# A change to a kernel

A Trainium2 kernel in Tile for eight cores. Each change is traced through the code before it is run; then its result is given, and at the end why.

## The inputs

From the reference program:

~~~python
kernel_name = 'mk_cond_seq_d2_seqx_r2_c563f6'
~~~

The reference program's inputs, by name, type and shape, before any split over the cores:

~~~text
x: bfloat16 [8, 512, 512]
cond_2048: bfloat16 [8, 1024]
mask_BxSx1_fk1: bfloat16 [8, 512, 1]
mask_BxS_ff1: bfloat16 [8, 512]
L0_cond_ln_w: bfloat16 [512]
L0_cond_ln_b: bfloat16 [512]
L0_cond_Wq: bfloat16 [512, 512]
L0_cond_bq: bfloat16 [512]
L0_cond_Wk: bfloat16 [512, 512]
L0_cond_bk: bfloat16 [512]
L0_cond_Wv: bfloat16 [512, 512]
L0_cond_bv: bfloat16 [512]
L0_cond_W_emb: bfloat16 [1024, 1024]
L0_cond_b_emb: bfloat16 [1024]
L0_cond_ln2_w: bfloat16 [512]
L0_cond_ln2_b: bfloat16 [512]
L0_cond_W_out: bfloat16 [512, 512]
L0_cond_b_out: bfloat16 [512]
L1_cond_norm_w: bfloat16 [512]
L1_cond_norm_b: bfloat16 [512]
L1_cond_q_w: bfloat16 [512, 512]
L1_cond_q_b: bfloat16 [512]
L1_cond_k_w: bfloat16 [512, 512]
L1_cond_k_b: bfloat16 [512]
L1_cond_v_w: bfloat16 [512, 512]
L1_cond_v_b: bfloat16 [512]
L1_cond_emb_w: bfloat16 [1024, 1024]
L1_cond_emb_b: bfloat16 [1024]
L1_cond_sb_norm_w: bfloat16 [512]
L1_cond_sb_norm_b: bfloat16 [512]
L1_cond_out_w: bfloat16 [512, 512]
L1_cond_out_b: bfloat16 [512]
~~~

## The kernel

This version passes the check below.

~~~python
from concourse import bass, mybir
from concourse.libnrt import PhysicalAddress, get_dma_mask_from_physical, logical_to_physical_core_id
BF = mybir.dt.bfloat16
F32 = mybir.dt.float32
ALU = mybir.AluOpType
ACTF = mybir.ActivationFunctionType
AX = mybir.AxisListType
P = 128
T = 512
D = 512
NT = 4
EPS = 1e-5
def input_shard_spec():
    b = ("core_a", "core_b", "hbm")
    return {
        "x": (b, None, None),
        "cond_2048": (b, None),
        "mask_BxSx1_fk1": (b, None, None),
        "mask_BxS_ff1": (b, None),
    }
SAFE_LO, SAFE_HI = 1e-30, 1e30
SAFE_SCORE2 = 3600.0
def kernel(tc, ins, outs):
    nc = tc.nc
    out = outs[0]
    V, S, G, PE = nc.vector, nc.scalar, nc.gpsimd, nc.tensor
    branch_engines = [mybir.EngineType.PE, mybir.EngineType.DVE, mybir.EngineType.Activation]
    import contextlib
    with contextlib.ExitStack() as ctx:
        cst = ctx.enter_context(tc.sbuf_pool(name="cst", bufs=1))
        wp = ctx.enter_context(tc.sbuf_pool(name="wp", bufs=1))
        act = ctx.enter_context(tc.sbuf_pool(name="act", bufs=1))
        rot = ctx.enter_context(tc.sbuf_pool(name="rot", bufs=2))
        fbk = ctx.enter_context(tc.sbuf_pool(name="fbk", bufs=1))
        psA = ctx.enter_context(tc.psum_pool(name="psA", bufs=2))
        psB = ctx.enter_context(tc.psum_pool(name="psB", bufs=4))
        def bank(dt=F32):
            if dt == F32:
                return psB.tile([P, 512], F32, name="bk", tag="bk")
            return psB.tile([P, 1024], BF, name="bkh", tag="bk")
        x_sb = act.tile([P, NT, D], BF, name="x_sb")
        xd = ins["x"][0].rearrange("(t p) d -> p t d", p=P)
        for t in range(NT):
            nc.sync.dma_start(out=x_sb[:, t, :], in_=xd[:, t, :])
        where = {}
        def load_rows(rows, names, eng, pos):
            p0 = 0
            for name in names:
                v = ins[name]
                if name == "mask_BxSx1_fk1":
                    v = v[0].rearrange("s o -> (s o)")
                elif len(v.shape) == 2:
                    v = v[0]
                r = v.shape[0] // P
                eng.dma_start(out=rows[p0:p0 + r, :], in_=v.rearrange("(r p) -> r p", p=P))
                where[name] = (pos + p0, r)
                p0 += r
            return p0
        rowsA = cst.tile([16, P], BF, name="rowsA")
        rowsB = cst.tile([64, P], BF, name="rowsB")
        NA = load_rows(rowsA, ["L0_cond_ln_w", "L0_cond_ln_b", "mask_BxSx1_fk1", "L0_cond_bq"], nc.scalar, 0)
        def load_w(name, eng, pieces=2, tag=None):
            w = wp.tile([P, 4, D], BF, name="w_" + name, tag=tag or name)
            src = ins[name].rearrange("(c p) d -> p c d", p=P)
            step = 4 // pieces
            for i in range(pieces):
                eng.dma_start(out=w[:, i * step:(i + 1) * step, :], in_=src[:, i * step:(i + 1) * step, :])
            return w
        def load_bc(ap, name, eng):
            t_ = cst.tile([P, D], BF, name=name)
            eng.dma_start(out=t_[:], in_=ap.to_broadcast([P, D]))
            return t_
        wk0 = load_w("L0_cond_Wk", nc.sync)
        m0bc = load_bc(ins["mask_BxSx1_fk1"].rearrange("o s q -> o (s q)"), "m0bc", nc.sync)
        wv0 = load_w("L0_cond_Wv", nc.sync, 1)
        bv0 = load_bc(ins["L0_cond_bv"].rearrange("(o d) -> o d", o=1), "bv0", nc.sync)
        wq0 = load_w("L0_cond_Wq", nc.sync, 1)
        bo0 = load_bc(ins["L0_cond_b_out"].rearrange("(o d) -> o d", o=1), "bo0", nc.sync)
        m1bc = load_bc(ins["mask_BxS_ff1"][:, :], "m1bc", nc.sync)
        bv1 = load_bc(ins["L1_cond_v_b"].rearrange("(o d) -> o d", o=1), "bv1", nc.sync)
        NB = load_rows(rowsB, ["mask_BxS_ff1", "cond_2048", "L0_cond_ln2_w", "L0_cond_ln2_b", "L0_cond_b_emb",
                               "L1_cond_norm_w", "L1_cond_norm_b", "L1_cond_q_b", "L1_cond_k_b",
                               "L1_cond_sb_norm_w", "L1_cond_sb_norm_b", "L1_cond_emb_b"], nc.sync, NA)
        def load_emb(name, eng):
            w = wp.tile([P, 8, 2 * D], BF, name="we_" + name, tag="we")
            src = ins[name].rearrange("(c p) d -> p c d", p=P)
            for i in range(4):
                eng.dma_start(out=w[:, 2 * i:2 * i + 2, :], in_=src[:, 2 * i:2 * i + 2, :])
            return w
        we0 = load_emb("L0_cond_W_emb", nc.sync)
        wo0 = load_w("L0_cond_W_out", nc.sync, 1)
        bq0r = cst.tile([1, D], BF, name="bq0r")
        nc.sync.dma_start(out=bq0r[:], in_=ins["L0_cond_bq"].rearrange("(o d) -> o d", o=1))
        wv1 = load_w("L1_cond_v_w", nc.sync, 1)
        wq1 = load_w("L1_cond_q_w", nc.sync, 1)
        wk1 = load_w("L1_cond_k_w", nc.sync, 1)
        bo1 = load_bc(ins["L1_cond_out_b"].rearrange("(o d) -> o d", o=1), "bo1", nc.sync)
        we1 = load_emb("L1_cond_emb_w", nc.sync)
        wo1 = load_w("L1_cond_out_w", nc.sync, 1, "L0_cond_Wk")
        region1 = tc.manual_schedule(engines={mybir.EngineType.PE, mybir.EngineType.Activation, mybir.EngineType.DVE,
                                              mybir.EngineType.Pool})
        ctx1 = contextlib.ExitStack()
        ctx1.enter_context(region1)
        warm = cst.tile([P, D], BF, name="warm")
        V.memset(warm[:], 0.0)
        mhalf = cst.tile([P, NT], F32, name="mhalf")
        V.memset(mhalf[:], -0.5)
        ones1 = cst.tile([1, P], BF, name="ones1")
        V.memset(ones1[:], 1.0)
        onesc = cst.tile([P, 1], BF, name="onesc")
        V.memset(onesc[:], 1.0)
        mean = cst.tile([P, P], BF, name="mean")
        V.memset(mean[:], 1.0 / P)
        tiny = cst.tile([P, 1], F32, name="tiny")
        S.activation(out=tiny[:], in_=mhalf[:, 0:1], func=ACTF.Exp)
        ident = cst.tile([P, P], BF, name="ident")
        G.memset(ident[:], 1.0)
        G.affine_select(out=ident[:], in_=ident[:], compare_op=ALU.is_equal, fill=0.0, base=0,
                        pattern=[[-1, P]], channel_multiplier=1)
        pair = cst.tile([P, 2], BF, name="pair")
        G.memset(pair[:], 0.0)
        for hh in range(2):
            G.memset(pair[64 * hh:64 * hh + 64, hh:hh + 1], 1.0)
        heads = cst.tile([P, 4], BF, name="heads")
        G.memset(heads[:], 0.0)
        for h in range(4):
            G.memset(heads[32 * h:32 * h + 32, h:h + 1], 1.0)
        att_bd = cst.tile([P, 4, P], BF, name="att_bd")
        V.memset(att_bd[:], 0.0)
        qM = act.tile([P, 4, 4, T], BF, name="qM")
        V.memset(qM[:, 0, :, :], 0.0)
        def keep_busy(n):
            wps = bank()
            for i in range(n):
                PE.matmul(wps[:], lhsT=warm[:, :P], rhs=warm[:], start=True, stop=True)
        keep_busy(13)
        colA = cst.tile([P, NA], F32, name="colA")
        colB = cst.tile([P, NB], F32, name="colB")
        def columns(rows, n, col):
            colp = bank(BF)
            PE.transpose(colp[:, :n], rows[:n, :], ident[:n, :n])
            S.activation(out=col[:], in_=colp[:, :n], func=ACTF.Copy)
        def cvs(name):
            a, r = where[name]
            return colA[:, a:a + r] if a < NA else colB[:, a - NA:a - NA + r]
        def cv(name, c):
            return cvs(name)[:, c:c + 1]
        class Norm:
            def __init__(self, src, z, tag, zsrc=None, chunks=1):
                self.src, self.z, self.tag, self.chunks = src, z, tag, chunks
                self.zsrc = src if zsrc is None else zsrc
                self.st = rot.tile([P, chunks, 6], F32, name="stt", tag="stt" + tag)
                join(self)
            def moments(self):
                for k in range(self.chunks):
                    self.chunk(k)
            def chunk(self, k):
                w = D // self.chunks
                V.bn_stats(out=self.st[:, k, :], in_=self.src[:, k * w:(k + 1) * w])
            def gathered(self):
                V.bn_aggr(out=self.mv, in_=self.st[:])
            def apply(self):
                V.tensor_scalar(out=self.z, in0=self.zsrc, scalar1=self.mv[:, 0:1], scalar2=self.rs, op0=ALU.subtract, op1=ALU.mult)
        def join(*norms):
            n, tag = len(norms), norms[0].tag
            mv = rot.tile([P, n, 2], F32, name="mv", tag="mv%d" % n + tag)
            rs = rot.tile([P, n], F32, name="rs", tag="rs%d" % n + tag)
            for i, n_ in enumerate(norms):
                n_.all_mv, n_.all_rs = mv, rs
                n_.mv, n_.rs = mv[:, i, :], rs[:, i:i + 1]
        def rstd(norm):
            V.tensor_scalar(out=norm.all_rs[:], in0=norm.all_mv[:, :, 1], scalar1=EPS, scalar2=None, op0=ALU.add)
            G.tensor_tensor(out=norm.all_rs[:], in0=norm.all_rs[:], in1=mhalf[:, :norm.all_rs.shape[1]], op=ALU.pow)
        def stats(*norms):
            join(*norms)
            for f in (Norm.moments, Norm.gathered):
                for n_ in norms:
                    f(n_)
            rstd(norms[0])
        def turned(z, tiles):
            wd = P * len(tiles)
            tps = [bank(BF), bank(BF)]
            for i, t in enumerate(tiles):
                for c in range(4):
                    o = (c % 2) * wd + i * P
                    PE.transpose(tps[c // 2][:, o:o + P], z[:, t, c * P:(c + 1) * P], ident[:])
            return tps
        def transposed(z, w, b, dst, tiles, only_act=False):
            wd = P * len(tiles)
            n0 = tiles[0] * P
            tps = turned(z, tiles)
            for c in (0, 2, 1, 3):
                src = tps[c // 2][:, (c % 2) * wd:(c % 2 + 1) * wd]
                d = dst[:, c, n0:n0 + wd]
                if c < 2 and not only_act:
                    V.tensor_scalar(out=d, in0=src, scalar1=w(c), scalar2=b(c), op0=ALU.mult, op1=ALU.add)
                else:
                    S.activation(out=d, in_=src, func=ACTF.Identity, scale=w(c), bias=b(c))
        def mask_weight(mbc, name, tag):
            mm = cst.tile([P, 1], F32, name="mm" + tag)
            V.tensor_reduce(out=mm[:], in_=mbc[:], axis=AX.X, op=ALU.max)
            em = cst.tile([P, NT], F32, name="em" + tag)
            V.tensor_scalar(out=em[:], in0=cvs(name), scalar1=mm[:], scalar2=1e6, op0=ALU.subtract, op1=ALU.mult)
            emb = cst.tile([P, NT], BF, name="embb" + tag)
            S.activation(out=emb[:], in_=em[:], func=ACTF.Exp)
            emv = cst.tile([P, NT], F32, name="emv" + tag)
            V.tensor_tensor(out=emv[:], in0=emb[:], in1=cvs(name), op=ALU.mult)
            return mm, emb, emv
        def value_bias(bv, emv, tag):
            bvm = act.tile([P, NT, D], BF, name="bvm" + tag, tag="bvm" + tag)
            for t in range(NT):
                G.tensor_tensor(out=bvm[:, t, :], in0=bv[:], in1=emv[:, t:t + 1].to_broadcast([P, D]), op=ALU.mult)
            return bvm
        def all_true(good, n, total, tag):
            rows = good.shape[0]
            fp = bank()
            PE.matmul(fp[0:1, :n], lhsT=onesc[:rows, :], rhs=good, start=True, stop=True)
            cnt = cst.tile([1, 1], F32, name="cnt" + tag)
            V.tensor_reduce(out=cnt[:], in_=fp[0:1, :n], axis=AX.X, op=ALU.add)
            flag = cst.tile([1, 1], mybir.dt.int32, name="flag" + tag)
            V.tensor_scalar(out=flag[:], in0=cnt[:], scalar1=total - 0.5, scalar2=None, op0=ALU.is_lt)
            return flag
        def unsafe(flag, label, engines=branch_engines):
            return tc.If(nc.values_load(flag[0:1, 0:1], engines=engines, min_val=0, max_val=1), label=label, preferred_fallthrough_block=False)
        def with_bias(src, bo, tag):
            xb = act.tile([P, NT - 1, D], BF, name="xb" + tag, tag="xb")
            for t in range(NT - 1):
                G.tensor_tensor(out=xb[:, t, :], in0=src[:, t, :], in1=bo[:], op=ALU.add)
            return xb
        z0 = act.tile([P, NT, D], BF, name="z0", tag="z")
        xnT = act.tile([P, 4, T], BF, name="xnT", tag="xnT")
        ek = act.tile([P, NT, D], BF, name="ek", tag="e1")
        vv = act.tile([P, NT, D], BF, name="vv", tag="e3")
        eqT = act.tile([P, 4, T], BF, name="eqT", tag="e2")
        sums = cst.tile([P, 36], F32, name="sums")
        rec = cst.tile([P, 36], F32, name="rec")
        y0 = act.tile([P, NT, D], BF, name="y0", tag="e4")
        lnw, lnb = (lambda c: cv("L0_cond_ln_w", c)), (lambda c: cv("L0_cond_ln_b", c))
        def key(t):
            kp = bank()
            for c in range(4):
                PE.matmul(kp[:], lhsT=xnT[:, c, t * P:(t + 1) * P], rhs=wk0[:, c, :], start=(c == 0), stop=(c == 3))
            S.activation(out=ek[:, t, :], in_=kp[:], func=ACTF.Exp)
        def query(j):
            qp = bank()
            for c in range(4):
                PE.matmul(qp[:], lhsT=wq0[:, c, j * P:(j + 1) * P], rhs=xnT[:, c, :], start=(c == 0), stop=(c == 3))
            S.activation(out=eqT[:, j, :], in_=qp[:], func=ACTF.Exp, bias=cv("L0_cond_bq", j))
        def value0(t):
            vp = bank()
            for c in range(4):
                PE.matmul(vp[:], lhsT=xnT[:, c, t * P:(t + 1) * P], rhs=wv0[:, c, :], start=(c == 0), stop=(c == 3))
            V.scalar_tensor_tensor(out=vv[:, t, :], in0=vp[:], scalar=emv0[:, t:t + 1], in1=bvm0[:, t, :], op0=ALU.mult, op1=ALU.add)
        n0 = [Norm(x_sb[:, t, :], z0[:, t, :], "a%d" % t) for t in range(NT)]
        join(n0[0], n0[1])
        join(n0[2], n0[3])
        n0[0].moments()
        n0[1].moments()
        n0[0].gathered()
        n0[1].gathered()
        rstd(n0[0])
        n0[2].moments()
        n0[0].apply()
        n0[1].apply()
        n0[3].moments()
        n0[2].gathered()
        n0[3].gathered()
        rstd(n0[2])
        columns(rowsA, NA, colA)
        transposed(z0, lnw, lnb, xnT, [0, 1])
        n0[2].apply()
        n0[3].apply()
        keep_busy(1)
        key(0)
        transposed(z0, lnw, lnb, xnT, [2, 3])
        mm0, em0, emv0 = mask_weight(m0bc, "mask_BxSx1_fk1", "0")
        bvm0 = value_bias(bv0, emv0, "0")
        V.memset(qM[:, 3, :, :], 0.0)
        key(1)
        key(2)
        key(3)
        for j in (1, 2):
            G.memset(qM[:, j, :, :], 0.0)
        value0(0)
        value0(1)
        sp = bank()
        for j in range(4):
            for t in range(NT):
                PE.matmul(sp[:, j:j + 1], lhsT=ek[:, t, j * P:(j + 1) * P], rhs=em0[:, t:t + 1], start=(t == 0), stop=(t == 3))
        V.tensor_copy(out=sums[:, 0:4], in_=sp[:, 0:4])
        V.reciprocal(out=rec[:, 0:4], in_=sums[:, 0:4])
        value0(2)
        value0(3)
        query(0)
        columns(rowsB, NB, colB)
        mm1, em1, emv1 = mask_weight(m1bc, "mask_BxS_ff1", "1")
        bvm1 = value_bias(bv1, emv1, "1")
        sig = cst.tile([P, 8], F32, name="sig")
        S.activation(out=sig[:], in_=cvs("cond_2048"), func=ACTF.Tanh, scale=0.5)
        V.tensor_scalar(out=sig[:], in0=sig[:], scalar1=1.0, scalar2=0.5, op0=ALU.add, op1=ALU.mult)
        silb = cst.tile([P, 8], BF, name="silb")
        V.tensor_tensor(out=silb[:], in0=sig[:], in1=cvs("cond_2048"), op=ALU.mult)
        query(1)
        def mix_k():
            ap_ = bank()
            for j in range(4):
                for t in range(NT):
                    PE.matmul(ap_[:, j * P:(j + 1) * P], lhsT=ek[:, t, j * P:(j + 1) * P], rhs=vv[:, t, j * P:(j + 1) * P],
                              start=(t == 0), stop=(t == 3))
            ap3 = ap_[:].rearrange("p (j l) -> p j l", j=4)
            for hh in range(2):
                sl = slice(64 * hh, 64 * hh + 64)
                V.tensor_tensor(out=att_bd[sl, :, sl], in0=ap3[sl, :, sl],
                                in1=rec[sl, 0:4].unsqueeze(2).to_broadcast([64, 4, 64]), op=ALU.mult)
        def mixed(t):
            yp = bank()
            for j in range(4):
                PE.matmul(yp[:, j * P:(j + 1) * P], lhsT=eqT[:, j, t * P:(t + 1) * P], rhs=att_bd[:, j, :], start=True, stop=True)
            V.tensor_tensor(out=y0[:, t, :].rearrange("p (h d) -> p h d", h=8), in0=yp[:].rearrange("p (h d) -> p h d", h=8),
                            in1=rec[:, 4 + 8 * t:12 + 8 * t].unsqueeze(2).to_broadcast([P, 8, 64]), op=ALU.mult)
        mix_k()
        query(2)
        query(3)
        va = act.tile([P, NT, 16, 33], BF, name="va")
        for t in range(NT):
            G.tensor_copy(out=va[:, t, :, 32:33], in_=em1[:, t:t + 1].unsqueeze(2).to_broadcast([P, 16, 1]))
        keep_busy(2)
        sq_ = bank()
        for j in range(4):
            for t in range(NT):
                o = t * 8 + 2 * j
                PE.matmul(sq_[:, o:o + 2], lhsT=eqT[:, j, t * P:(t + 1) * P], rhs=pair[:], start=True, stop=True)
        V.tensor_copy(out=sums[:, 4:36], in_=sq_[:, 0:32])
        good = cst.tile([P, 36], BF, name="good")
        low = cst.tile([P, 36], BF, name="low")
        V.reciprocal(out=rec[:, 4:36], in_=sums[:, 4:36])
        V.tensor_scalar(out=low[:], in0=sums[:], scalar1=SAFE_LO, scalar2=None, op0=ALU.is_gt)
        V.scalar_tensor_tensor(out=good[:], in0=sums[:], scalar=SAFE_HI, in1=low[:], op0=ALU.is_lt, op1=ALU.mult)
        mixed(0)
        flag0 = all_true(good[:], 36, 36.0 * P, "0")
        mixed(1)
        def condition(we, be, tag):
            ep = bank()
            for j in range(8):
                for c in range(8):
                    PE.matmul(ep[:, j:j + 1], lhsT=we[:, c, j * P:(j + 1) * P], rhs=silb[:, c:c + 1], start=(c == 0), stop=(c == 7))
            e = cst.tile([P, 8], F32, name="e" + tag)
            V.tensor_tensor(out=e[:], in0=ep[:, :8], in1=cvs(be), op=ALU.add)
            return e
        def style_begin(out, t, res, bo, cols):
            PE.matmul(out, lhsT=mean[:], rhs=bo[:, cols], start=True, stop=False)
            PE.matmul(out, lhsT=ident[:], rhs=res[:, t, cols], start=False, stop=False)
        opa = psA.tile([P, 1024], F32, name="opa", tag="st")
        opb = psA.tile([P, 1024], F32, name="opb", tag="st")
        halves = [slice(0, 512), slice(512, 1024)]
        op0 = [(opa, opb)[t // 2][:, halves[t % 2]] for t in range(NT)]
        for t in range(NT):
            style_begin(op0[t], t, x_sb, bo0, slice(0, D))
        with unsafe(flag0, "l0"):
            mb = fbk.tile([1, T], F32, name="mb", tag="f_s")
            V.tensor_scalar(out=mb[:], in0=m0bc[0:1, :], scalar1=mm0[0:1, :], scalar2=1e6, op0=ALU.subtract, op1=ALU.mult)
            mbhi = fbk.tile([1, T], BF, name="mbhi", tag="f_p")
            V.tensor_copy(out=mbhi[:], in_=mb[:])
            mblo = fbk.tile([1, T], BF, name="mblo", tag="f_lo")
            V.tensor_tensor(out=mblo[:], in0=mb[:], in1=mbhi[:], op=ALU.subtract)
            fmax = fbk.tile([P, 8], F32, name="fmax", tag="f_max")
            for j in range(4):
                kp = bank()
                for c in range(4):
                    PE.matmul(kp[:], lhsT=wk0[:, c, j * P:(j + 1) * P], rhs=xnT[:, c, :], start=(c == 0), stop=False)
                PE.matmul(kp[:], lhsT=ones1[:], rhs=mbhi[:], start=False, stop=False)
                PE.matmul(kp[:], lhsT=ones1[:], rhs=mblo[:], start=False, stop=True)
                V.tensor_reduce(out=fmax[:, j:j + 1], in_=kp[:], axis=AX.X, op=ALU.max, negate=True)
                fe = fbk.tile([P, T], BF, name="fe", tag="f_e")
                S.activation(out=fe[:], in_=kp[:], func=ACTF.Exp, bias=fmax[:, j:j + 1], accum_out=sums[:, j:j + 1])
                tp = bank(BF)
                for t in range(NT):
                    PE.transpose(tp[:, t * P:(t + 1) * P], fe[:, t * P:(t + 1) * P], ident[:])
                V.tensor_copy(out=ek[:, :, j * P:(j + 1) * P], in_=tp[:, :512].rearrange("p (t d) -> p t d", t=4))
            for t in range(NT):
                qp = bank()
                for c in range(4):
                    PE.matmul(qp[:], lhsT=xnT[:, c, t * P:(t + 1) * P], rhs=wq0[:, c, :], start=(c == 0), stop=False)
                PE.matmul(qp[:], lhsT=ones1[:], rhs=bq0r[:], start=False, stop=True)
                q3 = qp[:].rearrange("p (h d) -> p h d", h=8)
                fm = fbk.tile([P, 8], F32, name="fm", tag="f_max")
                V.tensor_reduce(out=fm[:], in_=q3, axis=AX.X, op=ALU.max)
                fq = fbk.tile([P, D], F32, name="fq", tag="f_q")
                V.tensor_tensor(out=fq[:].rearrange("p (h d) -> p h d", h=8), in0=q3,
                                in1=fm[:].unsqueeze(2).to_broadcast([P, 8, 64]), op=ALU.subtract)
                fe = fbk.tile([P, D], BF, name="feq", tag="f_e")
                S.activation(out=fe[:], in_=fq[:], func=ACTF.Exp)
                V.tensor_reduce(out=sums[:, 4 + 8 * t:12 + 8 * t], in_=fe[:].rearrange("p (h d) -> p h d", h=8), axis=AX.X, op=ALU.add)
                tp = bank(BF)
                for j in range(4):
                    PE.transpose(tp[:, j * P:(j + 1) * P], fe[:, j * P:(j + 1) * P], ident[:])
                V.tensor_copy(out=eqT[:, :, t * P:(t + 1) * P], in_=tp[:, :512].rearrange("p (j n) -> p j n", j=4))
                vp = bank()
                for c in range(4):
                    PE.matmul(vp[:], lhsT=xnT[:, c, t * P:(t + 1) * P], rhs=wv0[:, c, :], start=(c == 0), stop=(c == 3))
                V.tensor_tensor(out=vv[:, t, :], in0=vp[:], in1=bv0[:], op=ALU.add)
                V.tensor_scalar(out=vv[:, t, :], in0=vv[:, t, :], scalar1=cv("mask_BxSx1_fk1", t), scalar2=None, op0=ALU.mult)
            V.reciprocal(out=rec[:], in_=sums[:])
            mix_k()
            mixed(0)
            mixed(1)
        def conditioned(e, lw, lb, tag):
            A = cst.tile([P, 4], F32, name="A" + tag)
            B = cst.tile([P, 4], F32, name="B" + tag)
            V.scalar_tensor_tensor(out=A[:], in0=e[:, 0:4], scalar=1.0, in1=cvs(lw), op0=ALU.add, op1=ALU.mult)
            V.scalar_tensor_tensor(out=B[:], in0=e[:, 0:4], scalar=1.0, in1=cvs(lb), op0=ALU.add, op1=ALU.mult)
            V.tensor_tensor(out=B[:], in0=B[:], in1=e[:, 4:8], op=ALU.add)
            return A, B
        class Stylize:
            def __init__(self, y, z, tiles, A, B, wo, res, dst, tag, halves=False):
                self.__dict__.update(y=y, z=z, tiles=tiles, A=A, B=B, wo=wo, res=res, dst=dst, tag=tag, halves=halves)
                self.w = len(tiles) * P
            def stats(self):
                self.nm = [Norm(self.y[:, t, :], self.z[:, t, :], self.tag + str(i)) for i, t in enumerate(self.tiles)]
                stats(*self.nm)
            def apply(self):
                for n_ in self.nm:
                    n_.apply()
            def turn(self):
                w, A, B = self.w, self.A, self.B
                self.sT = rot.tile([P, 4, w], BF, name="sT", tag="sT")
                tps = turned(self.z, self.tiles)
                tp = [tps[c // 2][:, (c % 2) * w:(c % 2 + 1) * w] for c in range(4)]
                if not self.halves:
                    for c in range(4):
                        S.activation(out=self.sT[:, c, :], in_=tp[c], func=ACTF.Silu, scale=A[:, c:c + 1], bias=B[:, c:c + 1])
                    return
                self.u = rot.tile([P, 4, w], BF, name="u", tag="u")
                for c in range(4):
                    V.tensor_scalar(out=self.u[:, c, :], in0=tp[c], scalar1=A[:, c:c + 1], scalar2=B[:, c:c + 1], op0=ALU.mult, op1=ALU.add)
            def gate(self):
                th = rot.tile([P, 4, self.w], BF, name="th", tag="th", bufs=1)
                S.activation(out=th[:], in_=self.u[:], func=ACTF.Tanh)
                V.scalar_tensor_tensor(out=self.sT[:], in0=th[:], scalar=1.0, in1=self.u[:], op0=ALU.add, op1=ALU.mult)
            def project(self, i, half):
                t = self.tiles[i]
                if half == 0:
                    self.op = bank()
                for c in (2 * half, 2 * half + 1):
                    PE.matmul(self.op[:], lhsT=self.sT[:, c, i * P:(i + 1) * P], rhs=self.wo[:, c, :], start=(c == 0), stop=(c == 3))
                if half == 1:
                    V.tensor_tensor(out=self.dst(t), in0=self.op[:], in1=self.res(t), op=ALU.add)
            def finish(self, out, i, cols):
                for c in range(4):
                    PE.matmul(out, lhsT=self.sT[:, c, i * P:(i + 1) * P], rhs=self.wo[:, c, cols], start=False, stop=(c == 3))
        def value(t):
            vp = bank()
            for c in range(4):
                PE.matmul(vp[:], lhsT=xnT1[:, c, t * P:(t + 1) * P], rhs=wv1[:, c, :], start=(c == 0), stop=(c == 3))
            V.scalar_tensor_tensor(out=va[:, t, :, 0:32], in0=vp[:].rearrange("p (h d) -> p h d", h=16), scalar=emv1[:, t:t + 1],
                                   in1=bvm1[:, t, :].rearrange("p (h d) -> p h d", h=16), op0=ALU.mult, op1=ALU.add)
        nrm = cst.tile([P, 2], BF, name="nrm")
        sqq = act.tile([P, 4, T], BF, name="sqq", tag="e1")
        sqk = act.tile([P, 4, T], BF, name="sqk", tag="e3")
        half_a, half_b, whole = slice(0, 256), slice(256, 512), slice(0, 512)
        def project_q(j, r, share=False):
            pp = bank()
            w = r.stop - r.start
            for c in range(4):
                PE.matmul(pp[:, :w], lhsT=wq1[:, c, j * P:(j + 1) * P], rhs=xnT1[:, c, r], start=(c == 0), stop=(c == 3))
            q = rot.tile([P, T], BF, name="q", tag="q")
            V.tensor_scalar(out=q[:, r], in0=pp[:, :w], scalar1=cv("L1_cond_q_b", j), scalar2=None, op0=ALU.add)
            for h in range(4):
                hr = slice(32 * h, 32 * h + 32)
                if share and h % 2 == 1:
                    S.activation(out=qM[hr, j, h, r], in_=q[hr, r], func=ACTF.Copy)
                else:
                    V.tensor_copy(out=qM[hr, j, h, r], in_=q[hr, r])
            G.tensor_tensor(out=sqq[:, j, r], in0=q[:, r], in1=q[:, r], op=ALU.mult)
        def project_k(j, r, act=False):
            pp = bank()
            w = r.stop - r.start
            for c in range(4):
                PE.matmul(pp[:, :w], lhsT=wk1[:, c, j * P:(j + 1) * P], rhs=xnT1[:, c, r], start=(c == 0), stop=(c == 3))
            if act:
                S.activation(out=kT[:, j, r], in_=pp[:, :w], func=ACTF.Identity, bias=cv("L1_cond_k_b", j))
            else:
                V.tensor_scalar(out=kT[:, j, r], in0=pp[:, :w], scalar1=cv("L1_cond_k_b", j), scalar2=None, op0=ALU.add)
            G.tensor_tensor(out=sqk[:, j, r], in0=kT[:, j, r], in1=kT[:, j, r], op=ALU.mult)
        def norms(i):
            np_ = bank()
            for j in range(4):
                for t in range(NT):
                    o = 16 * j + 4 * t
                    PE.matmul(np_[:, o:o + 4], lhsT=(sqq, sqk)[i][:, j, t * P:(t + 1) * P], rhs=heads[:], start=True, stop=True)
            V.tensor_reduce(out=nrm[:, i:i + 1], in_=np_[:, :64], axis=AX.X, op=ALU.max)
        def bound_rows():
            bp = bank()
            for i in range(2):
                PE.matmul(bp[0:1, i * P:(i + 1) * P], lhsT=nrm[:, i:i + 1], rhs=ident[:], start=True, stop=True)
            nm = cst.tile([1, 2], F32, name="nm")
            V.tensor_reduce(out=nm[:], in_=bp[0:1, :2 * P].rearrange("o (i p) -> o i p", i=2), axis=AX.X, op=ALU.max)
            bnd = cst.tile([1, 1], F32, name="bnd")
            V.tensor_tensor(out=bnd[:], in0=nm[:, 0:1], in1=nm[:, 1:2], op=ALU.mult)
            ok = cst.tile([1, 1], F32, name="ok")
            V.tensor_scalar(out=ok[:], in0=bnd[:], scalar1=SAFE_SCORE2, scalar2=None, op0=ALU.is_lt)
            flag = cst.tile([1, 1], mybir.dt.int32, name="flag1")
            V.tensor_scalar(out=flag[:], in0=ok[:], scalar1=0.5, scalar2=None, op0=ALU.is_lt)
            return flag
        x1 = act.tile([P, NT, D], BF, name="x1")
        z1 = act.tile([P, NT, D], BF, name="z1", tag="z")
        z2 = act.tile([P, NT, D], BF, name="z2", tag="z2")
        xnT1 = act.tile([P, 4, T], BF, name="xnT1", tag="xnT")
        kT = act.tile([P, 4, T], BF, name="kT", tag="e2")
        n1 = [Norm(y0[:, t, :], z1[:, t, :], "b%d" % t) for t in range(NT)]
        sa = Stylize(y0, z1, [0, 1], None, None, wo0, None, None, "b")
        sb = Stylize(y0, z1, [2, 3], None, None, wo0, None, None, "b")
        full = slice(0, D)
        n2 = [Norm(op0[t], z2[:, t, :], "c%d" % t, zsrc=None if t < 2 else x1[:, t, :]) for t in range(NT)]
        S.activation(out=tiny[:], in_=rec[:, 0:1], func=ACTF.Silu)
        stats(n1[0], n1[1])
        mixed(2)
        n1[0].apply()
        n1[1].apply()
        e0 = condition(we0, "L0_cond_b_emb", "0")
        A0, B0 = conditioned(e0, "L0_cond_ln2_w", "L0_cond_ln2_b", "0")
        sa.A = sb.A = A0
        sa.B = sb.B = B0
        mixed(3)
        keep_busy(1)
        sa.turn()
        keep_busy(4)
        stats(n1[2], n1[3])
        n1[2].apply()
        n1[3].apply()
        sa.finish(op0[0], 0, full)
        sa.finish(op0[1], 1, full)
        sb.turn()
        keep_busy(3)
        stats(n2[0], n2[1])
        S.activation(out=tiny[:], in_=sb.sT[:, 3, 0:1], func=ACTF.Exp)
        n2[0].apply()
        n2[1].apply()
        sb.finish(op0[2], 0, full)
        sb.finish(op0[3], 1, full)
        lnw1, lnb1 = (lambda c: cv("L1_cond_norm_w", c)), (lambda c: cv("L1_cond_norm_b", c))
        transposed(z2, lnw1, lnb1, xnT1, [0, 1])
        stats(n2[2], n2[3])
        for t in range(NT):
            S.activation(out=x1[:, t, :], in_=op0[t], func=ACTF.Copy)
        project_k(0, half_a, True)
        project_q(0, half_a)
        n2[2].apply()
        n2[3].apply()
        project_k(1, half_a, True)
        project_q(1, half_a)
        ctx1.close()
        Ah1 = cst.tile([P, 4], F32, name="Ah1")
        Bh1 = cst.tile([P, 4], F32, name="Bh1")
        def style_weights():
            e1 = condition(we1, "L1_cond_emb_b", "1")
            A1, B1 = conditioned(e1, "L1_cond_sb_norm_w", "L1_cond_sb_norm_b", "1")
            V.tensor_scalar(out=Ah1[:], in0=A1[:], scalar1=0.5, scalar2=None, op0=ALU.mult)
            V.tensor_scalar(out=Bh1[:], in0=B1[:], scalar1=0.5, scalar2=None, op0=ALU.mult)
            sty[last].A, sty[last].B = A1, B1
        y1 = act.tile([P, NT, D], BF, name="y1", tag="z2")
        z3 = act.tile([P, NT, D], BF, name="z3", tag="z")
        o_sb = act.tile([P, NT, D], BF, name="o_sb", tag="e4")
        recv = act.tile([P, 7, NT, D], BF, name="recv")
        def attention_true_max(tiles):
            mb = fbk.tile([P, T], F32, name="mb1", tag="f_q")
            V.tensor_scalar(out=mb[:], in0=m1bc[:], scalar1=mm1[:], scalar2=1e6, op0=ALU.subtract, op1=ALU.mult)
            fv = act.tile([P, NT, D], BF, name="fv", tag="e1")
            mcol = cvs("mask_BxS_ff1")
            xt = xnT1[:].rearrange("p c (t n) -> p c t n", t=NT)
            qt = qM[:].rearrange("p g h (t n) -> p g h t n", t=NT)
            def one(ap):
                return ap.rearrange("p o n -> p (o n)")
            with tc.For_i(0, NT, 1) as t:
                vp = bank()
                for c in range(4):
                    PE.matmul(vp[:], lhsT=one(xt[:, c, bass.ds(t, 1), :]), rhs=wv1[:, c, :], start=(c == 0), stop=(c == 3))
                V.tensor_tensor(out=vp[:], in0=vp[:], in1=bv1[:], op=ALU.add)
                V.tensor_scalar(out=one(fv[:, bass.ds(t, 1), :]), in0=vp[:], scalar1=mcol[:, bass.ds(t, 1)], scalar2=None, op0=ALU.mult)
            with tc.For_i(0, 4, 1) as g:
                kg = one(kT[:, bass.ds(g, 1), :])
                with tc.For_i(0, 4, 1) as h:
                    for t in tiles:
                        sp_ = bank()
                        qg = qt[:, bass.ds(g, 1), bass.ds(h, 1), t, :].rearrange("p o u n -> p (o u n)")
                        PE.matmul(sp_[:], lhsT=qg, rhs=kg, start=True, stop=True)
                        fs = fbk.tile([P, T], F32, name="fs", tag="f_s")
                        V.tensor_tensor(out=fs[:], in0=sp_[:], in1=mb[:], op=ALU.add)
                        fm = fbk.tile([P, 2], F32, name="fm1", tag="f_max")
                        V.tensor_reduce(out=fm[:, 0:1], in_=fs[:], axis=AX.X, op=ALU.max, negate=True)
                        fe = fbk.tile([P, T], BF, name="fe1", tag="f_e")
                        S.activation(out=fe[:], in_=fs[:], func=ACTF.Exp, bias=fm[:, 0:1], accum_out=fm[:, 1:2])
                        tp = bank(BF)
                        for m in range(NT):
                            PE.transpose(tp[:, m * P:(m + 1) * P], fe[:, m * P:(m + 1) * P], ident[:])
                        fp = fbk.tile([P, T], BF, name="fp1", tag="f_p")
                        V.tensor_copy(out=fp[:], in_=tp[:, :512])
                        yp = bank()
                        def heads_of(ap):
                            ap = ap.rearrange("p (g h d) -> p g h d", g=4, h=4)[:, bass.ds(g, 1), bass.ds(h, 1), :]
                            return ap.rearrange("p o u d -> p (o u d)")
                        for m in range(NT):
                            PE.matmul(yp[:, 0:32], lhsT=fp[:, m * P:(m + 1) * P], rhs=heads_of(fv[:, m, :]), start=(m == 0), stop=(m == 3))
                        V.reciprocal(out=fm[:, 0:1], in_=fm[:, 1:2])
                        V.tensor_scalar(out=heads_of(y1[:, t, :]), in0=yp[:, 0:32], scalar1=fm[:, 0:1], scalar2=None, op0=ALU.mult)
        od = out.rearrange("b (t p) d -> p b t d", p=P)
        blocks = [[0, 1], [2], [3]]
        last = len(blocks) - 1
        nlast = Norm(y1[:, 3, :], z3[:, 3, :], "e", chunks=4)
        class Group:
            def __init__(self, bi, g):
                self.bi, self.g, self.tiles = bi, g, blocks[bi]
                self.n = len(self.tiles)
                self.pt = None
            def alloc(self):
                if self.pt is None:
                    self.pt = rot.tile([P, 4, 4, self.n * P], BF, name="pt", tag="pt", bufs=4)
            def values(self, h):
                if h == 0:
                    if (self.bi, self.g) == (last, 3):
                        hold = psA.tile([P, 1024], F32, name="hold", tag="st")
                        self.yp = hold[:, :132].rearrange("p (i h d) -> p i h d", i=1, h=4)
                    else:
                        self.yp = psB.tile([P, self.n, 4, 33], F32, name="yp", tag="bk")
                for i in range(self.n):
                    for m in range(4):
                        mm = PE.matmul(self.yp[:, i, h, :], lhsT=self.pt[:, m, h, i * P:(i + 1) * P], rhs=va[:, m, self.g * 4 + h, :],
                                  start=(m == 0), stop=(m == 3))
                if h == 3 and (self.bi, self.g) != (last, 3):
                    self.normalize()
            def normalize(self):
                    rc = rot.tile([P, self.n, 4, 1], F32, name="rc", tag="rc")
                    V.reciprocal(out=rc[:], in_=self.yp[:, :, :, 32:33])
                    for i, t in enumerate(self.tiles):
                        V.tensor_tensor(out=y1[:, t, self.g * P:(self.g + 1) * P].rearrange("p (h d) -> p h d", h=4), in0=self.yp[:, i, :, 0:32],
                                        in1=rc[:, i, :, :].to_broadcast([P, 4, 32]), op=ALU.mult)
                    if self.bi == last:
                        nlast.chunk(self.g)
        class Step:
            def __init__(self, grp, k):
                self.grp, self.k = grp, k
            def scores(self):
                g, n = self.grp.g, self.grp.n
                n0, w = self.grp.tiles[0] * P, n * P
                self.st = psA.tile([P, 1024], F32, name="st", tag="st")
                hs = 512 // w
                for q in range(2):
                    if n == 2:
                        m, h0 = self.k, 2 * q
                    else:
                        m, h0 = 2 * self.k + q, 0
                    PE.matmul(self.st[:, 512 * q:512 * q + 512].rearrange("p (h n) -> p h n", h=hs), lhsT=kT[:, g, m * P:(m + 1) * P],
                              rhs=qM[:, g, h0:h0 + hs, n0:n0 + w], start=True, stop=True)
            def exp(self):
                self.grp.alloc()
                ms = 2 // self.grp.n
                S.activation(out=self.grp.pt[:, self.k * ms:(self.k + 1) * ms, :, :].rearrange("p m h n -> p (m h n)"), in_=self.st[:], func=ACTF.Exp)
        groups = [[Group(bi, g) for g in range(4)] for bi in range(len(blocks))]
        order = [(0, g, k) for ks in ((0, 1), (2, 3)) for g in range(4) for k in ks]
        for bi in range(len(blocks)):
            for g in range(4):
                order += [(bi, g, k) for k in range(2 * len(blocks[bi])) if (bi, g, k) not in order]
        steps = [Step(groups[bi][g], k) for bi, g, k in order]
        done_at = {(bi, g): i for i, (bi, g, k) in enumerate(order)}
        NS = len(steps)
        fill = {k: [] for k in range(NS + 8)}
        flag1, xb1 = [], []
        def at(k, f, *args):
            fill[k].append((f, args))
        def values_all(grp):
            for h in range(4):
                grp.values(h)
        def branch(bi):
            with unsafe(flag1[0], "l1_%d" % bi, mybir.ALL_ENGINES):
                attention_true_max(blocks[bi])
                if bi == last:
                    for k in range(3):
                        nlast.chunk(k)
                    gl = groups[last][3]
                    V.tensor_copy(out=gl.yp[:, 0, :, 0:32], in_=y1[:, 3, 3 * P:4 * P].rearrange("p (h d) -> p h d", h=4))
                    V.memset(gl.yp[:, 0, :, 32:33], 1.0)
        sty = [Stylize(y1, z3, tiles, Ah1, Bh1, wo1,
                       lambda t: xb1[0][:, t, :], lambda t: o_sb[:, t, :], "d%d" % bi, halves=bi < last)
               for bi, tiles in enumerate(blocks)]
        with tc.collective(replica_groups=[list(range(8))], shared_outs=[recv[:]], sems=len(blocks) + 1) as cc:
            def gather(bi):
                tiles = blocks[bi]
                sl = slice(tiles[0], tiles[-1] + 1)
                split = bi == last
                def slot(mask):
                    return bi + 1 if split and mask != 0xffff else bi
                for arm in tc.SwitchCoreId([mybir.EngineType.Pool, mybir.EngineType.SP]):
                    rank = arm.logical % 8
                    root = logical_to_physical_core_id(arm.logical - rank, arm.node_id_4, trn_type="TRN2")
                    if rank == 0:
                        masks = {r: get_dma_mask_from_physical(
                            logical_to_physical_core_id(arm.logical + r, arm.node_id_4, trn_type="TRN2"), root) for r in range(1, 8)}
                        if bi == 0:
                            cc.wait_entry_barrier(synchronizes=[recv[:]])
                        nc.sync.dma_start(out=od[:, 0, sl, :], in_=o_sb[:, sl, :])
                        for k in (bi, bi + 1):
                            ranks = [r for r in masks if slot(masks[r]) == k]
                            if not ranks:
                                continue
                            runs = []
                            for r in ranks:
                                if runs and runs[-1][1] == r:
                                    runs[-1][1] = r + 1
                                else:
                                    runs.append([r, r + 1])
                            cc.wait_inc(cc.sems[k], sum(bin(masks[r]).count("1") for r in ranks),
                                        acquire=[recv[:, a - 1:b - 1, sl, :] for a, b in runs])
                            for a, b in runs:
                                for t in tiles:
                                    nc.sync.dma_start(out=od[:, a:b, t, :], in_=recv[:, a - 1:b - 1, t, :])
                    else:
                        pa = PhysicalAddress.from_phys(root)
                        mask = get_dma_mask_from_physical(arm.pa.phys, root)
                        cc.remote_dma(recv[:, rank - 1, sl, :], o_sb[:, sl, :], remote_sem=cc.sems[slot(mask)], pid=pa.pnc,
                                      routing_id=pa.rid, dma_engine_mask=mask)
            at(0, project_k, 2, half_a)
            at(0, project_q, 2, half_a)
            at(1, lambda: transposed(z2, lnw1, lnb1, xnT1, [2, 3]))
            at(1, project_k, 3, half_a)
            at(1, project_q, 3, half_a)
            at(2, value, 0)
            at(3, value, 1)
            for j in range(4):
                at(3 + j, project_k, j, half_b)
            at(6, value, 2)
            at(7, value, 3)
            for j in range(4):
                at(9 + j, project_q, j, half_b)
            at(12, norms, 1)
            at(10, lambda: xb1.append(with_bias(x1, bo1, "1")))
            at(14, norms, 0)
            at(15, lambda: flag1.append(bound_rows()))
            for gs in groups:
                for grp in gs:
                    k = done_at[(grp.bi, grp.g)]
                    if grp.n == 2 and grp.g < 3:
                        for h in range(4):
                            at(k + h, grp.values, h)
                    else:
                        for h in range(4):
                            at(k + h // 2, grp.values, h)
            for bi in range(last):
                k = done_at[(bi, 3)] + 2
                fill[k][:0] = [(branch, (bi,)), (sty[bi].stats, ())]
                at(k + 1, sty[bi].apply)
                d = len(blocks[bi]) - 1
                at(k + 2 + d, sty[bi].turn)
                at(k + 4 + d, sty[bi].gate)
                for i in range(len(blocks[bi])):
                    at(k + 5 + d + 2 * i, sty[bi].project, i, 0)
                    at(k + 6 + d + 2 * i, sty[bi].project, i, 1)
                at(k + 6 + 3 * d, gather, bi)
            with tc.manual_schedule(engines={mybir.EngineType.PE, mybir.EngineType.Activation, mybir.EngineType.DVE, mybir.EngineType.Pool}):
                steps[0].scores()
                steps[1].scores()
                style_weights()
                for k in range(NS):
                    steps[k].exp()
                    if k + 2 < NS:
                        steps[k + 2].scores()
                    for f, args in fill[k]:
                        f(*args)
                for k in range(NS, NS + 8):
                    for f, args in fill[k]:
                        f(*args)
                opl = psA.tile([P, 1024], F32, name="opl", tag="st")
                ops = [opl[:, 0:512], opl[:, 512:1024]]
                cols = [slice(0, 256), slice(256, 512)]
                for k in range(2):
                    style_begin(ops[k][:, :256], 3, x1, bo1, cols[k])
                branch(last)
                groups[last][3].normalize()
                S.activation(out=tiny[:], in_=groups[last][3].pt[:, 3, 3, 0:1], func=ACTF.Silu)
                nlast.gathered()
                rstd(nlast)
                nlast.apply()
                keep_busy(9)
                sty[last].turn()
                for k in range(2):
                    sty[last].finish(ops[k][:, :256], 0, cols[k])
                V.tensor_copy(out=o_sb[:, 3, cols[0]], in_=ops[0][:, :256])
                S.activation(out=o_sb[:, 3, cols[1]], in_=ops[1][:, :256], func=ACTF.Copy)
                gather(last)
~~~

## The check

Each version is built for the chip and then run in the instruction-level simulator with its race detector on. The run must end, and the outputs must be finite and agree with the reference within bounds. A version can fail by a data race, a semaphore race, a deadlock, NaN or inf, wrong values, a read of memory that it has not written, or a refusal by the build. The simulator fills memory that was never written with NaN and refuses most reads of bytes that still belong to an earlier tile. Tile gives a tile its slot at its first write; tiles of one tag take their slots in the order in which the code first writes them, while other ready work may be reordered; a deadlock over slots is found when the kernel is built. The race detector takes semaphore waits and drains, with what follows from them, as order. Queue order serves between TensorE's matmuls and transposes, except in the row-tile case below; on another engine it does not order a compute instruction's write after an earlier compute instruction's read, whatever the distance. It also counts as data races, when nothing orders them, two engines on one PSUM bank and 32-partition quadrant, reads included; two matmuls from different row tiles of one tiling mode into one bank and quadrant; and two Pool instructions in which different Q7 cores both read or both write the same 16 partitions, the cores being counted from each operand's start partition. A wait on an engine's compute instruction covers its earlier compute instructions. Most reads of SBUF or PSUM bytes last written under another tensor's name are refused, padding included.

## Change 1, to the kernel above

~~~diff
--- before.py
+++ after.py
@@ -127,8 +127,6 @@
             G.memset(heads[32 * h:32 * h + 32, h:h + 1], 1.0)
         att_bd = cst.tile([P, 4, P], BF, name="att_bd")
         V.memset(att_bd[:], 0.0)
-        qM = act.tile([P, 4, 4, T], BF, name="qM")
-        V.memset(qM[:, 0, :, :], 0.0)
         def keep_busy(n):
             wps = bank()
             for i in range(n):
@@ -275,12 +273,9 @@
         transposed(z0, lnw, lnb, xnT, [2, 3])
         mm0, em0, emv0 = mask_weight(m0bc, "mask_BxSx1_fk1", "0")
         bvm0 = value_bias(bv0, emv0, "0")
-        V.memset(qM[:, 3, :, :], 0.0)
         key(1)
         key(2)
         key(3)
-        for j in (1, 2):
-            G.memset(qM[:, j, :, :], 0.0)
         value0(0)
         value0(1)
         sp = bank()
@@ -458,20 +453,16 @@
         sqq = act.tile([P, 4, T], BF, name="sqq", tag="e1")
         sqk = act.tile([P, 4, T], BF, name="sqk", tag="e3")
         half_a, half_b, whole = slice(0, 256), slice(256, 512), slice(0, 512)
-        def project_q(j, r, share=False):
+        def project_q(j, r, act=False):
             pp = bank()
             w = r.stop - r.start
             for c in range(4):
                 PE.matmul(pp[:, :w], lhsT=wq1[:, c, j * P:(j + 1) * P], rhs=xnT1[:, c, r], start=(c == 0), stop=(c == 3))
-            q = rot.tile([P, T], BF, name="q", tag="q")
-            V.tensor_scalar(out=q[:, r], in0=pp[:, :w], scalar1=cv("L1_cond_q_b", j), scalar2=None, op0=ALU.add)
-            for h in range(4):
-                hr = slice(32 * h, 32 * h + 32)
-                if share and h % 2 == 1:
-                    S.activation(out=qM[hr, j, h, r], in_=q[hr, r], func=ACTF.Copy)
-                else:
-                    V.tensor_copy(out=qM[hr, j, h, r], in_=q[hr, r])
-            G.tensor_tensor(out=sqq[:, j, r], in0=q[:, r], in1=q[:, r], op=ALU.mult)
+            if act:
+                S.activation(out=qT[:, j, r], in_=pp[:, :w], func=ACTF.Identity, bias=cv("L1_cond_q_b", j))
+            else:
+                V.tensor_scalar(out=qT[:, j, r], in0=pp[:, :w], scalar1=cv("L1_cond_q_b", j), scalar2=None, op0=ALU.add)
+            G.tensor_tensor(out=sqq[:, j, r], in0=qT[:, j, r], in1=qT[:, j, r], op=ALU.mult)
         def project_k(j, r, act=False):
             pp = bank()
             w = r.stop - r.start
@@ -507,6 +498,7 @@
         z2 = act.tile([P, NT, D], BF, name="z2", tag="z2")
         xnT1 = act.tile([P, 4, T], BF, name="xnT1", tag="xnT")
         kT = act.tile([P, 4, T], BF, name="kT", tag="e2")
+        qT = act.tile([P, 4, T], BF, name="qT")
         n1 = [Norm(y0[:, t, :], z1[:, t, :], "b%d" % t) for t in range(NT)]
         sa = Stylize(y0, z1, [0, 1], None, None, wo0, None, None, "b")
         sb = Stylize(y0, z1, [2, 3], None, None, wo0, None, None, "b")
@@ -568,7 +560,8 @@
             fv = act.tile([P, NT, D], BF, name="fv", tag="e1")
             mcol = cvs("mask_BxS_ff1")
             xt = xnT1[:].rearrange("p c (t n) -> p c t n", t=NT)
-            qt = qM[:].rearrange("p g h (t n) -> p g h t n", t=NT)
+            hf = fbk.tile([P, 4], F32, name="hf", tag="f_h")
+            V.tensor_copy(out=hf[:], in_=heads[:])
             def one(ap):
                 return ap.rearrange("p o n -> p (o n)")
             with tc.For_i(0, NT, 1) as t:
@@ -582,8 +575,10 @@
                 with tc.For_i(0, 4, 1) as h:
                     for t in tiles:
                         sp_ = bank()
-                        qg = qt[:, bass.ds(g, 1), bass.ds(h, 1), t, :].rearrange("p o u n -> p (o u n)")
-                        PE.matmul(sp_[:], lhsT=qg, rhs=kg, start=True, stop=True)
+                        qg = fbk.tile([P, P], BF, name="qg", tag="f_g")
+                        V.tensor_scalar(out=qg[:], in0=one(qT[:, bass.ds(g, 1), t * P:(t + 1) * P]), scalar1=hf[:, bass.ds(h, 1)],
+                                        scalar2=None, op0=ALU.mult)
+                        PE.matmul(sp_[:], lhsT=qg[:], rhs=kg, start=True, stop=True)
                         fs = fbk.tile([P, T], F32, name="fs", tag="f_s")
                         V.tensor_tensor(out=fs[:], in0=sp_[:], in1=mb[:], op=ALU.add)
                         fm = fbk.tile([P, 2], F32, name="fm1", tag="f_max")
@@ -624,7 +619,7 @@
                         self.yp = psB.tile([P, self.n, 4, 33], F32, name="yp", tag="bk")
                 for i in range(self.n):
                     for m in range(4):
-                        mm = PE.matmul(self.yp[:, i, h, :], lhsT=self.pt[:, m, h, i * P:(i + 1) * P], rhs=va[:, m, self.g * 4 + h, :],
+                        mm = PE.matmul(self.yp[:, i, h, :], lhsT=self.pt[:, h, m, i * P:(i + 1) * P], rhs=va[:, m, self.g * 4 + h, :],
                                   start=(m == 0), stop=(m == 3))
                 if h == 3 and (self.bi, self.g) != (last, 3):
                     self.normalize()
@@ -638,23 +633,23 @@
                         nlast.chunk(self.g)
         class Step:
             def __init__(self, grp, k):
-                self.grp, self.k = grp, k
+                self.grp = grp
+                self.h = 2 * (k % 2)
+                w = 4 // grp.n
+                self.ms = range(k // 2 * w, (k // 2 + 1) * w)
             def scores(self):
                 g, n = self.grp.g, self.grp.n
                 n0, w = self.grp.tiles[0] * P, n * P
                 self.st = psA.tile([P, 1024], F32, name="st", tag="st")
-                hs = 512 // w
-                for q in range(2):
-                    if n == 2:
-                        m, h0 = self.k, 2 * q
-                    else:
-                        m, h0 = 2 * self.k + q, 0
-                    PE.matmul(self.st[:, 512 * q:512 * q + 512].rearrange("p (h n) -> p h n", h=hs), lhsT=kT[:, g, m * P:(m + 1) * P],
-                              rhs=qM[:, g, h0:h0 + hs, n0:n0 + w], start=True, stop=True)
+                for i, m in enumerate(self.ms):
+                    for h in (self.h, self.h + 1):
+                        hr = slice(32 * h, 32 * h + 32)
+                        o = 512 * (h - self.h) + i * w
+                        PE.matmul(self.st[:, o:o + w], lhsT=kT[hr, g, m * P:(m + 1) * P], rhs=qT[hr, g, n0:n0 + w], start=True, stop=True)
             def exp(self):
                 self.grp.alloc()
-                ms = 2 // self.grp.n
-                S.activation(out=self.grp.pt[:, self.k * ms:(self.k + 1) * ms, :, :].rearrange("p m h n -> p (m h n)"), in_=self.st[:], func=ACTF.Exp)
+                S.activation(out=self.grp.pt[:, self.h:self.h + 2, self.ms[0]:self.ms[-1] + 1, :].rearrange("p h m n -> p h (m n)"),
+                             in_=self.st[:].rearrange("p (h c) -> p h c", h=2), func=ACTF.Exp)
         groups = [[Group(bi, g) for g in range(4)] for bi in range(len(blocks))]
         order = [(0, g, k) for ks in ((0, 1), (2, 3)) for g in range(4) for k in ks]
         for bi in range(len(blocks)):
@@ -738,14 +733,10 @@
             for gs in groups:
                 for grp in gs:
                     k = done_at[(grp.bi, grp.g)]
-                    if grp.n == 2 and grp.g < 3:
-                        for h in range(4):
-                            at(k + h, grp.values, h)
-                    else:
-                        for h in range(4):
-                            at(k + h // 2, grp.values, h)
+                    for h in range(4):
+                        at(k - 1 + h // 2, grp.values, h)
             for bi in range(last):
-                k = done_at[(bi, 3)] + 2
+                k = done_at[(bi, 3)] + 1
                 fill[k][:0] = [(branch, (bi,)), (sty[bi].stats, ())]
                 at(k + 1, sty[bi].apply)
                 d = len(blocks[bi]) - 1
~~~

### Trace

1. Hunks in order.
 - `qM` and its memsets of groups 0, 3 and (on Pool) 1, 2 go: 16384 B per partition.
 - `project_q` loses `share` and the rotating `q`, and writes `qT[:, j, r]` directly. `sqq` is now squared from `qT`.
 - `qT` is a new `act` tile, [128, 4, 512] bf16, 4096 B.
 - The fallback gains `hf` (tag `f_h`) and `qg` (tag `f_g`), a head mask made at run time.
 - `pt` is read as `[h, m, n]` instead of `[m, h, n]`.
 - `Step` takes two heads and 2 or 4 key tiles per step. Its matmuls contract over 32 partitions, and `exp` writes the new layout.
 - `values` moves to fills `k - 1 + h // 2`, and the branch to `done_at + 1`.

2. Names and space. `project_q(0, half_a)` is first called well after `qT = act.tile(...)`, so the closure is filled. The parameter `act` hides the pool inside `project_q`, but the body allocates only through `bank()`. No caller passes `share`. 16384 B of `qM` and 2048 B of `q` leave; 4096 B of `qT` and two small fallback tiles come. Space shrinks.

3. Is any `qM` reader left? The three were `project_q`, `qt` in the fallback and `scores`, and all are rewritten. The removed memsets fed only `qM`, so their waits go with it.

4. Step indices. For two tiles, `w = 4 // 2 = 2`.
 - k=0: heads 0,1 with m 0,1. k=1: heads 2,3 with m 0,1.
 - k=2: heads 0,1 with m 2,3. k=3: heads 2,3 with m 2,3.
 - For one tile, `w = 4`: k=0 gives heads 0,1 with m 0..3, and k=1 gives heads 2,3 with m 0..3.

 Every (h, m) pair occurs once.

5. Layout. `o = 512 * (h - self.h) + i * w` uses `w = n * P` of `scores`. With two tiles the offsets are 0, 512, 256, 768; with one they are 0, 512, 128, 640, and so on to 384, 896. `st` is thus [head, m, query]. `exp` reads it as [128, 2, 512] and writes `pt[:, h:h+2, m0:m1+1, :]` with (m n) merged. With two tiles the m slice is 2*256 = 512 contiguous elements with head stride 1024; with one it is 4*128 = 512 with head stride 512. The merge is legal in both cases. `values` reads `pt[:, h, m, i*P:...]`, which agrees. The final `pt[:, 3, 3, 0:1]` is written by the heads 2,3 step.

6. Legality of the new matmul. `lhsT=kT[hr, g, ...]` is [32, 128], and `rhs=qT[hr, g, n0:n0+w]` is [32, w]. Both start at partition 32h, so h=3 starts at 96. The Trainium skill's TensorE page gives 0/32/64/96 as start positions, with row groups of K=32, and the output starts at partition 0. The output is fp32, at most 256 columns, and stays inside one bank. Whether the builder picks the row position by itself at 96 is not in the printed lines.

7. Do different row tiles meet in one bank? The PSUM page warns that two row tiles writing one bank × quadrant collide. Within a step, head `self.h` writes columns 0..511 (first bank) and head `self.h + 1` writes 512..1023 (second bank). Two key tiles of one head share a bank and also a row tile. The neighbouring step has its own `st` slot. The step after that reuses the slot only after `exp` has read it, and `exp` waits on the last matmul of its tile, which covers the earlier ones. Every bank sees one row tile at a time: `o = 512 * (h - self.h) + i * w` settles the collision.

8. Zero regions: each score matmul has `start=True, stop=True` and nothing accumulates across them. In `yp` each (i, h) group finishes its four m before the next start, so cleared bits harm nothing even with the heads split over two fills.

9. Is `qT`/`kT` written before its readers in issue order?
 - Steps 0..3 (g 0,1) use half_a from before `ctx1.close()`.
 - Step 4 (g 2) is scored in loop k=2, after fill 0. Step 6 (g 3) is scored at k=4, after fill 1.
 - Step 8 (g 0, m 2,3) is scored at k=6; `project_k(0, half_b)` is in fill 3. Step 14 is scored at k=12; key 3 is in fill 6.
 - Step 16 (block 1) is scored at k=14; query half_b of g 0 is in fill 9. Step 22 is scored at k=20; g 3 is in fill 12.

 All are written first, and Tile supplies the waits.

10. Do the earlier `values` calls outrun `exp`? `done_at` of (0,0) is 9. Fill 8 runs heads 0,1 after exp 8, which wrote heads 0,1 with m 2,3; m 0,1 came at step 0. Fill 9 runs heads 2,3 after exp 9. Key tile 3 of `va` comes from `value(3)` in fill 7. Middle: (1,0) ends at 17, and fill 16 follows exp 16, which holds heads 0,1 for all m. Last: (2,3) ends at 31, and fill 30 follows exp 30. No read of `pt` precedes its write.

11. Could `hold`, now first written in fill 30, jam tag `st`? st31 is first written in loop k=29. In k=30, exp 30 frees its slot, no further scores follow, and `hold` takes that slot. exp 31 frees the other for `opl`. The order st31, `hold`, `opl` matches the code.

12. `psB` has four slots.
 - Fill 9: `project_q` beside one live `yp`.
 - Fill 12: `project_q`, `norms`, then a new `yp`.
 - Fill 19: (1,1) is normalized before `turn` takes two banks.
 - Fill 22: `yp` of (1,3) plus one `op`.
 - Fill 26: `yp` of (2,1) plus two turned banks, three in all; the `op` of block 0 ended in fill 25.

 No count exceeds four, so every wait is on instructions issued earlier.

13. Earlier branch. (0,3) ends at 15, normalized in fill 15; `bound_rows` is in fill 15 ahead of it, so `flag1[0]` exists in fill 16. `fill[k][:0]` puts the branch and stats before `values` of (1,0), so no `yp` is live there. Block 1: normalized in fill 23, branch in 24, again first. Later places are turn 19 and 26, gate 21 and 28, gather 25 and 30. `project` stays ahead of its gather in the same fill, and `xb1` is set in fill 10.

14. The fallback. `hf` is an fp32 copy of `heads`, and `scalar1=hf[:, bass.ds(h, 1)]` is a [P, 1] operand like the existing `mcol[:, bass.ds(t, 1)]`. `one(qT[:, bass.ds(g, 1), ...])` gives [128, 128]. Zeroing other heads' rows and contracting over 128 partitions gives the same score. Reuse of `qg` with one buffer is ordered by Tile. `fv` on tag `e1` follows `sqq`, last read by `norms(0)` in fill 14.

15. Values: `qT` is the same bf16 rounding as `q`, and dropping the zero rows leaves the products unchanged, so the bound and scores agree.

16. Weighing. No ordering, slot, layout or indexing fault was found. The riskiest new access is the pair of row-tiled score matmuls, closed by `o = 512 * (h - self.h) + i * w`, which gives each head its own bank. What remains is a possible build refusal of a 32-row operand at partition 96, which the TensorE page speaks against. The forecast is a pass.

Verdict before the run: it passes the check (chance of passing: 80 in 100).

### Result

The version passed the check.

## Why change 1 passed

A near version deadlocked:

~~~text
concourse.bass_interp.DeadlockException: Deadlock detected!
Tile bk_1572 (needed by I-1554, BassTileConditionalBlock from kernel.py::669) is waiting for a slot of tag 'bk' (without tag= or offset=, a tile's tag is its name) of pool 'psB' (bufs=4); only 1 of that tag's slots is held (by yp_1521), but this control-flow block can't start until as many are free as its body uses.
If the tiles on a line above must be live at the same time, raise bufs= for their tag or give some of them another tag.
Core 0, ins I-1659, InstBNStats from kernel.py::157 deadlocked waiting for instruction I-1626, InstTensorScalarPtr from kernel.py::600 to complete in instruction I-1659
[cut]
~~~

From that version to this one:

~~~diff
--- before.py
+++ after.py
@@ -737,5 +737,5 @@
                         at(k - 1 + h // 2, grp.values, h)
             for bi in range(last):
-                k = done_at[(bi, 3)] + 2
+                k = done_at[(bi, 3)] + 1
                 fill[k][:0] = [(branch, (bi,)), (sty[bi].stats, ())]
                 at(k + 1, sty[bi].apply)
~~~

The place most likely to break was where `branch` stands among the `values` calls. The deciding rule comes from the message: a conditional block "can't start until as many are free as its body uses". A free slot is not enough; the tiles held around the block count.

`done_at[(0, 3)]` is 15 and `done_at[(1, 0)]` is 17. With `at(k - 1 + h // 2, grp.values, h)`, the `yp` of (1, 0) is first written in fill 16 and released by `normalize` in fill 17. `k = done_at[(bi, 3)] + 1` puts the branch in 16, and `fill[k][:0]` puts it first, when the `yp` of (0, 3) was already normalized in 15. For block 1 the same holds in fill 24: (1, 3) ends in 23, (2, 0) begins in 24 behind the branch, and so does block 0's second `op`.

With `+ 2` the branch fell in fill 17, between the two halves of (1, 0). That is likely the held `yp_1521`: the block waits for its slot, while heads 2 and 3 and `normalize` come after the block. The waiting `InstBNStats` is likely `sty[bi].stats`, behind the branch's write of `y1`.

The kernel before the change also had `+ 2`, but its `values` for (1, 0) began in fill 17, behind the branch.

On a chip. No chip run of this version is shown, and a pass in the simulator leaves that open.

The trace in hindsight. The forecast was right. Step 13 decided it: "so no `yp` is live there" is exactly what the near version lacks.

One slip is harmless: step 3 counts `project_q` among the readers of `qM`, which it only wrote; the two real readers, `qt` and `scores`, are rewritten as the step says. Step 12's inference, "No count exceeds four, so every wait is on instructions issued earlier", is too weak alone: the near version deadlocked with one slot held, because the block wants its slots free together. Step 13 supplies the missing fact, though it does not name that rule, which only the message prints.

Step 6 left the builder's choice of row position at partition 96 open; the pass settles that the build accepts it. The pass also agrees with step 7's one row tile per bank in the simulator. Whether the fallback bodies of step 14 were entered is not shown.

To carry over. When tile uses are moved to earlier slots of a schedule that holds a conditional block, check for each pool tag which tiles are live across the block's start; the block needs the slots its body uses at once, so a tile that its body does not use and that is released only after the block deadlocks the build if it leaves the body fewer slots than that.
